# A change to a kernel

A Trainium2 kernel in raw Bass. Each change is traced through the code before it is run; then its result is given, and at the end why.

## The inputs

The reference program's inputs, by name, type and shape:

~~~text
x: float32 [2, 512, 128]
ctx_1024: float32 [2, 77, 128]
L0_attn_w_q: float32 [128, 64]
L0_attn_w_k: float32 [128, 64]
L0_attn_w_v1: float32 [128, 64]
L0_attn_w_v2: float32 [64, 128]
L0_xattn_Wq: float32 [128, 128]
L0_xattn_bq: float32 [128]
L0_xattn_Wk: float32 [128, 128]
L0_xattn_bk: float32 [128]
L0_xattn_Wv: float32 [128, 128]
L0_xattn_bv: float32 [128]
L0_xattn_Wp: float32 [128, 128]
L0_xattn_bp: float32 [128]
L0_ffn_rw1: float32 [128, 128]
L0_ffn_rb1: float32 [128]
L0_ffn_rw2: float32 [128, 8]
L0_ffn_rb2: float32 [8]
L0_ffn_ew1: float32 [8, 128, 256]
L0_ffn_eb1: float32 [8, 256]
L0_ffn_ew2: float32 [8, 256, 128]
L0_ffn_eb2: float32 [8, 128]
~~~

## The kernel

This version passes the check below.

~~~python
import concourse.bass as bass
from concourse import mybir
B, S, D = 2, 512, 128
P = 128
NT = S // P
KD = 64
TC = 77
NH, HD = 16, 8
HG = 4
NG = NH // HG
GR = HG * HD
REPS = 3
QR = REPS * GR
MR = 2 * HG
GK = HG * TC
NC = 3
CR = -(-GK // NC)
CROWS = [min(CR, GK - c * CR) for c in range(NC)]
NE, FH, TOPK = 8, 256, 2
FC = FH // P
NU = NE * FC
EPS = 1e-5
MASKED = -3.0e38
S1_ORDER = ("S00 S01 M00 P10 T00 M01 S10 S02 A00 M10 T01 M02 S11 S03 A01 R00 T10 M11 T02 M03 R01 S12 "
            "A10 A02 T11 M12 T03 R02 S13 R10 A11 A03 M13 R03 T12 N00 N01 R11 A12 N02 X01 T13 R12 L00 A13 R13 L01 "
            "N10 N11 N12 X11 L02")
NS = 3
C_ID, C_CAUSAL, C_HMASK, C_VMASK, C_IOTA = 0, 128, 256, 260, 272
C_PICK = 280
C_END = 288
X_WQ, X_WK, X_WV, X_WP = 0, 384, 768, 896
X_BQ, X_BV, X_BP, X_END = 1024, 1028, 1156, 1284
F_RW1, F_RW2, F_RB1, F_EB1, F_RB2, F_END = 0, 128, 136, 137, 153, 161
def schedule():
    out = []
    def add(b, *steps):
        for step in steps:
            name, _, i = step.partition(":")
            out.append((name, b, int(i or 0)))
    def tile1(k, b, n, what):
        steps = {"S": ("scores1",), "M": ("rowmax1", "exp1"), "T": ("probs_T", "probs_copy"),
                 "A": ("attend1",), "R": ("rowinv", "residual1", "stats1")}[what]
        add(b, *(f"{s}:{n}" for s in steps))
    units = [(b, j) for b in range(B) for j in range(NG)]
    def unit(k, name, i=0, per=1):
        if 0 <= k < len(units):
            b, j = units[k]
            out.append((name, b, per * j + i))
    def slot(k):
        unit(k - 1, "keyscores2", 0, NC)
        unit(k + 1, "scores2", 0, NT)
        unit(k - 1, "exp2", 0, NC)
        unit(k + 1, "rowmax2", 0, NT)
        unit(k - 1, "keyscores2", 1, NC)
        unit(k + 1, "scores2", 1, NT)
        unit(k - 1, "exp2", 1, NC)
        unit(k + 1, "rowmax2", 1, NT)
        unit(k, "maxima_T")
        unit(k, "maxima_row")
        unit(k + 2, "query")
        unit(k + 2, "query_hi")
        unit(k + 1, "scores2", 2, NT)
        unit(k - 1, "keyscores2", 2, NC)
        unit(k + 2, "query_lo")
        unit(k + 1, "rowmax2", 2, NT)
        unit(k - 1, "exp2", 2, NC)
        unit(k + 1, "scores2", 3, NT)
        unit(k + 1, "rowmax2", 3, NT)
        unit(k + 1, "max_split")
    add(0, "norm1:0", "norm1:1", "context_T", "context_copy", "keys", "keys_hi", "values",)
    add(0, "x_T:0", "x_copy:0")
    add(1, "norm1:1")
    add(0, "keys_lo", "value_rows", "project1", "g_copy", "val_copy")
    add(1, "keys", "keys_hi", "keys_lo", "values", "value_rows")
    for what in S1_ORDER.split():
        kind, b, n = what[0], int(what[1]), int(what[2])
        if kind == "P":
            add(b, "x_T:0", "x_copy:0", "project1", "g_copy", "val_copy")
        elif kind == "N":
            add(b, f"norm2:{n}")
        elif kind == "X":
            add(b, "x_T:1", "x_copy:1")
        elif kind == "L":
            slot(n - 2)
        else:
            tile1(0, b, n, kind)
    def attend2(b, *parts):
        add(b, *(f"attend2:{p}" for p in parts))
    for k in range(1, len(units) + 1):
        slot(k)
        if k == 5:
            attend2(0, 0, 1)
        if k == 6:
            attend2(0, 2)
            add(0, "den_copy")
            attend2(0, 3)
        if k == 7:
            attend2(0, 4)
            add(0, "den_T", "den_inverse")
            attend2(0, 5)
            add(0, "num_copy")
    add(0, "den_back", "y_scale")
    attend2(1, 0)
    add(0, "project", "residual2", "norm3:0", "norm3:1", "norm3:2")
    attend2(1, 1, 2)
    add(1, "den_copy")
    attend2(1, 3, 4, 5)
    add(1, "num_copy")
    def finish2(b):
        yield ["den_T", "den_inverse"]
        yield ["den_back", "y_scale"]
        yield ["project", "residual2"]
        for part in range(3):
            yield [f"norm3:{part}"]
    def experts(b):
        yield ["t_T:2", "t_copy:2", "router", "router_silu", "t_lo"]
        yield ["hidden:0", "silu:0", "logits", "top2:0", "tanh"]
        yield ["hidden:1", "silu:1", "top2:1"]
        yield ["hidden:2", "weights_T", "silu:2", "weights_copy", "weights_split"]
        yield ["weight_row:0", "scale:0"]
        for u in range(NU):
            step = []
            if u + 1 < NU:
                if (u + 1) % FC == 0:
                    step.append(f"weight_row:{(u + 1) // FC}")
                step.append(f"scale:{u + 1}")
            if 3 <= u + 2 < NU:
                step += [f"hidden:{u + 2}", f"silu:{u + 2}"]
            step.append(f"expert:{u}")
            yield step
        yield ["y_copy", "finish", "add_rows"]
    first = list(experts(0))
    second = list(finish2(1)) + list(experts(1))
    for n in range(max(len(first), len(second))):
        for b, steps in ((0, first), (1, second)):
            if n < len(steps):
                add(b, *steps[n])
    return out
def uses(steps, kinds):
    count, use = [0] * B, {}
    for step, b, i in steps:
        if step in kinds:
            use[step, b, i] = count[b]
            count[b] += 1
    return use
def decoder_block(nc, x, ctx, consts, self_w, cross_w, bk_row, ffn_w, eb2, ew1, ew2, out):
    f32, f32r, bf16, u32, i32 = (mybir.dt.float32, mybir.dt.float32r, mybir.dt.bfloat16,
                                 mybir.dt.uint32, mybir.dt.int32)
    ALU, ACT, AX = mybir.AluOpType, mybir.ActivationFunctionType, mybir.AxisListType
    def sb(name, shape, dt=f32):
        return nc.alloc_sbuf_tensor(name, shape, dt)
    def sb2(name, shape, dt=f32):
        return [sb(f"{name}{b}", shape, dt) for b in range(B)]
    def sem(name):
        return nc.alloc_semaphore(name)
    def sem2(name):
        return [sem(f"{name}{b}") for b in range(B)]
    def r(ap):
        return ap.bitcast(f32r)
    x_sb = sb2("x_sb", [P, NT, D])
    cst = sb("cst", [P, C_END])
    ident = cst[:, C_ID:C_ID + P]
    ident_b = sb("ident_b", [P, P], bf16)
    causal_b = sb("causal_b", [P, P], bf16)
    selfw = sb("selfw", [KD, 4 * P])
    crossw = sb("crossw", [P, X_END])
    bkrow = sb("bkrow", [1, NG * QR + TC])
    ffnw = sb("ffnw", [P, F_END])
    eb2_sb = sb("eb2_sb", [NE, D])
    ctx_sb = sb("ctx_sb", [TC, B, D])
    w1_sb = sb("w1_sb", [P, NE, FH])
    w2_sb = sb("w2_sb", [P, NE, FC, D])
    w1_hi = sb("w1_hi", [P, NE, FH])
    w1_lo = sb("w1_lo", [P, NE, FH])
    stats = sb("stats", [P, 3, B, NT, 6])
    meanvar = sb("meanvar", [P, 3, B, NT, 2])
    ln_var = sb("ln_var", [P, 3, B, NT])
    ln_half = sb("ln_half", [P, 3, B, NT], i32)
    ln_root = sb("ln_root", [P, 3, 4, B, NT], i32)
    ln_tmp = sb("ln_tmp", [P, 3, 6, B, NT])
    xn = sb2("xn", [P, NT, D])
    a_sb = sb("a_sb", [P, P])
    w12 = sb("w12", [P, P])
    xT = sb2("xT", [P, S])
    gT = sb2("gT", [P, S])
    val = sb2("val", [P, NT, D])
    negmax = sb("negmax", [P, B, NT])
    rowsum = sb("rowsum", [P, B, NT])
    rowinv_sb = sb("rowinv", [P, B, NT])
    prob = [[sb(f"prob{b}_{i}", [P, (i + 1) * P]) for i in range(NT)] for b in range(B)]
    probT = [[sb(f"probT{b}_{i}", [P, (i + 1) * P]) for i in range(NT)] for b in range(B)]
    x1 = sb2("x1", [P, NT, D])
    x1b = sb2("x1b", [P, NT, D])
    ctxT = sb("ctxT", [P, B, HG, TC])
    k_split = sb2("k_split", [QR + MR, NG, TC])
    k_diag = sb2("k_diag", [QR + MR, NG, GK])
    v_rows = sb2("v_rows", [CR, NC, D])
    v_diag = sb2("v_diag", [CR, NC, D])
    ones_diag = sb("ones_diag", [CR, NC, GR])
    q_split = [[sb(f"q_split{b}_{j}", [QR + MR, S]) for j in range(NG)] for b in range(B)]
    max2 = sb("max2", [P, B, NG, NT, HG])
    max2_split = sb("max2_split", [P, B, NG, NT, MR])
    prob2 = [[sb(f"prob2_{b}_{n}", [P, S]) for n in range(NG * NC)] for b in range(B)]
    den_inv = sb("den_inv", [P, B, NT, NH])
    den_sb = [prob[b][NT - 1] for b in range(B)]
    num_sb = [probT[b][NT - 1] for b in range(B)]
    den_inv8, yT = val, gT
    x2 = x1b
    res = x_sb
    tT_hi = sb2("tT_hi", [P, S])
    tT_lo = sb2("tT_lo", [P, S])
    logits = sb("logits", [P, B, NT, NE])
    top8 = sb("top8", [P, B, NT, 8])
    top8_at = sb("top8_at", [P, B, NT, 8], u32)
    top_at = sb("top_at", [P, B, NT, TOPK])
    gap = sb("gap", [P, B, NT])
    gap_tanh = sb("gap_tanh", [P, B, NT])
    w_top = sb("w_top", [P, B, TOPK, NT])
    w_hot = sb("w_hot", [P, B, TOPK, NT, NE])
    w_part = sb("w_part", [P, B, TOPK, NT, NE])
    w_all = sb("w_all", [P, B, NT, NE])
    wT_split = sb2("wT_split", [32 + NE, S])
    pick = sb("pick", [32 + NE, NE])
    tT = [prob2[b][0] for b in range(B)]
    routT = [prob2[b][1] for b in range(B)]
    y_sb = [prob2[b][2] for b in range(B)]
    hid = [prob2[b][3:3 + NS] for b in range(B)]
    hidw = [prob2[b][3 + NS:3 + 2 * NS] for b in range(B)]
    wT = [prob2[b][3 + 2 * NS] for b in range(B)]
    out_sb = x1
    bank = [[nc.alloc_psum_tensor(f"bank{b}_{n}", [P, 512], f32) for n in range(4)] for b in range(B)]
    T, U, V, W = ([bank[b][n] for b in range(B)] for n in range(4))
    d_const, d_self, d_ctx, d_cross, d_bk, d_ffn, d_eb2, d_ew1, d_ew2, d_out = (
        sem(n) for n in ("d_const", "d_self", "d_ctx", "d_cross", "d_bk", "d_ffn", "d_eb2", "d_ew1",
                         "d_ew2", "d_out"))
    d_x = sem2("d_x")
    dve_step, pool_step, mask_ready, aw_mm, aw_ready, ctxT_mm, ctxT_ready, ones_ready, pick_ready, w1_ready = (
        sem(n) for n in ("dve_step", "pool_step", "mask_ready", "aw_mm", "aw_ready", "ctxT_mm",
                         "ctxT_ready", "ones_ready", "pick_ready", "w1_ready"))
    norm_ready, norm_T_mm, norm_T_ready = (sem2(n) for n in ("norm_ready", "norm_T_mm", "norm_T_ready"))
    g_mm, g_ready, v_mm, v_ready = (sem2(n) for n in ("g_mm", "g_ready", "v_mm", "v_ready"))
    k_mm, k_hi, k_lo, k_ready = (sem2(n) for n in ("k_mm", "k_hi", "k_lo", "k_ready"))
    v2_mm, v2_rows, v2_ready = (sem2(n) for n in ("v2_mm", "v2_rows", "v2_ready"))
    s_mm, s_max, p_ready = (sem2(n) for n in ("s_mm", "s_max", "p_ready"))
    pT_mm, pT_ready, o_mm, x1_ready, x1b_ready = (
        sem2(n) for n in ("pT_mm", "pT_ready", "o_mm", "x1_ready", "x1b_ready"))
    inv_ready, stat_ready, aggr_ready = (sem2(n) for n in ("inv_ready", "stat_ready", "aggr_ready"))
    q_mm, q_hi, vw_read = (sem2(n) for n in ("q_mm", "q_hi", "vw_read"))
    s2_mm, m_split, tu_mm, tu_read = (sem2(n) for n in ("s2_mm", "m_split", "tu_mm", "tu_read"))
    den_mm, num_mm, den_ready, num_ready, dT_mm, dinv_ready, rT_mm, yT_ready, wp_mm, x2_ready = (
        sem2(n) for n in ("den_mm", "num_mm", "den_ready", "num_ready", "dT_mm", "dinv_ready", "rT_mm", "yT_ready",
                          "wp_mm", "x2_ready"))
    res_ready, tT_hi_ready, tT_lo_ready, hid_mm, rout_ready, lg_mm, lg_ready, gap_ready, tanh_ready = (
        sem2(n) for n in ("res_ready", "tT_hi_ready", "tT_lo_ready", "hid_mm", "rout_ready", "lg_mm",
                          "lg_ready", "gap_ready", "tanh_ready"))
    w_ready, wT_mm, wT_full, wT_hi, wT_lo = (
        sem2(n) for n in ("w_ready", "wT_mm", "wT_full", "wT_hi", "wT_lo"))
    wb_mm, z_mm, silu_ready, hidw_ready, e_mm, y_ready, yo_mm, out_ready = (
        sem2(n) for n in ("wb_mm", "z_mm", "silu_ready", "hidw_ready", "e_mm", "y_ready", "yo_mm",
                          "out_ready"))
    SCHEDULE = schedule()
    vw_use = uses(SCHEDULE, ("query", "scores2"))
    tu_use = {at: n + 1 for at, n in uses(SCHEDULE, ("maxima_T", "keyscores2")).items()}
    x_rows = x.rearrange("b (t p) d -> p b t d", p=P)
    out_rows = out.rearrange("b (t p) d -> p b t d", p=P)
    with nc.Block() as block:
        @block.sync
        def _(sp):
            sp.dma_start(x_sb[0][:, :, :], x_rows[:, 0]).then_inc(d_x[0], 16)
            sp.dma_start(cst[:, :], consts).then_inc(d_const, 16)
            sp.dma_start(x_sb[1][:, :, :], x_rows[:, 1]).then_inc(d_x[1], 16)
            sp.dma_start(w1_sb[:, :, :], ew1.rearrange("e d h -> d e h")).then_inc(d_ew1, 16)
            sp.dma_start(ffnw[:, :], ffn_w).then_inc(d_ffn, 16)
            sp.dma_start(eb2_sb[:, :], eb2).then_inc(d_eb2, 16)
            for b in range(B):
                sp.wait_ge(out_ready[b], 1)
                sp.dma_start(out_rows[:, b], out_sb[b][:, :, :]).then_inc(d_out, 16)
            sp.wait_ge(d_out, 16 * B)
        @block.gpsimd
        def _(pool):
            g = nc.gpsimd
            steps = [0]
            def link(ins):
                steps[0] += 1
                ins.then_inc(pool_step, 1)
                pool.wait_ge(pool_step, steps[0])
            for b in range(B):
                link(g.memset(k_split[b][QR:QR + MR, :, :], 1.0))
            for b in range(B):
                link(g.memset(wT_split[b][:, :], 0.0))
            pool.wait_ge(d_const, 16)
            g.tensor_copy(ident_b[:, :], ident).then_inc(mask_ready, 1)
            g.tensor_copy(causal_b[:, :], cst[:, C_CAUSAL:C_CAUSAL + P]).then_inc(mask_ready, 1)
            vmask = cst[0:CR, C_VMASK:C_VMASK + NC * HG]
            g.tensor_copy(ones_diag[:, :, :].rearrange("p c (h d) -> p (c h) d", d=HD),
                          vmask.unsqueeze(2).broadcast_to([CR, NC * HG, HD])).then_inc(ones_ready, 1)
            hmask = cst[0:QR + MR, C_HMASK:C_HMASK + HG]
            for b in range(B):
                pool.wait_ge(k_lo[b], 1)
                for j in range(NG):
                    g.tensor_tensor(
                        r(k_diag[b][:, j, :]).rearrange("p (h t) -> p h t", h=HG),
                        k_split[b][:, j, :].unsqueeze(1).broadcast_to([QR + MR, HG, TC]),
                        hmask.unsqueeze(2).broadcast_to([QR + MR, HG, TC]), ALU.mult).then_inc(k_ready[b], 1)
            for b in range(B):
                for c in range(NC):
                    k = CROWS[c]
                    pool.wait_ge(v2_rows[b], c + 1)
                    g.tensor_tensor(
                        v_diag[b][0:k, c, :].rearrange("p (j h d) -> p j h d", j=NG, h=HG),
                        v_rows[b][0:k, c, :].rearrange("p (j h d) -> p j h d", j=NG, h=HG),
                        vmask[0:k, c * HG:(c + 1) * HG].unsqueeze(1).unsqueeze(3)
                        .broadcast_to([k, NG, HG, HD]), ALU.mult).then_inc(v2_ready[b], 1)
            g.tensor_copy(r(pick[:, :]), cst[0:32 + NE, C_PICK:C_PICK + NE]).then_inc(pick_ready, 1)
            pool.wait_ge(d_ew1, 16)
            for e in range(NE):
                link(g.tensor_copy(r(w1_hi[:, e, :]), w1_sb[:, e, :]))
                g.tensor_tensor(r(w1_lo[:, e, :]), w1_sb[:, e, :], w1_hi[:, e, :],
                                ALU.subtract).then_inc(w1_ready, 1)
                if e % 4 == 3:
                    b = e // 4
                    pool.wait_ge(x1_ready[b], NT)
                    g.tensor_tensor(x1b[b][:, :, :], x1[b][:, :, :],
                                    crossw[:, X_BP:X_BP + D].unsqueeze(1).broadcast_to([P, NT, D]),
                                    ALU.add).then_inc(x1b_ready[b], 1)
            for b in range(B):
                pool.wait_ge(norm_ready[b], 3 * NT)
                g.tensor_tensor(res[b][:, :, :], x2[b][:, :, :], xn[b][:, :, :], ALU.add).then_inc(res_ready[b], 1)
        @block.scalar
        def _(act):
            a = nc.scalar
            act.dma_start(selfw[:, :], self_w).then_inc(d_self, 16)
            act.dma_start(ctx_sb[:, :, :], ctx.rearrange("b t d -> t b d")).then_inc(d_ctx, 16)
            act.dma_start(crossw[:, :], cross_w).then_inc(d_cross, 16)
            act.dma_start(bkrow[:, :], bk_row).then_inc(d_bk, 16)
            act.dma_start(w2_sb[:, :, :, :], ew2.rearrange("e (c h) d -> h e c d", h=P)).then_inc(d_ew2, 16)
            act.wait_ge(aw_mm, 1)
            a.activation(a_sb[:, :], T[1][:, 0:P], ACT.Copy, scale=float(KD) ** -0.5).then_inc(aw_ready, 1)
            a.activation(w12[:, :], T[1][:, P:2 * P], ACT.Copy).then_inc(aw_ready, 1)
            def x_copy(b, stage):
                act.wait_ge(norm_T_mm[b], stage + 1)
                a.activation(xT[b][:, :], T[b][:, :], ACT.Copy).then_inc(norm_T_ready[b], 1)
            def context_copy(b, _):
                act.wait_ge(ctxT_mm, 1)
                for n in range(B):
                    a.activation(ctxT[:, n, :, :], W[0][:, n * TC:(n + 1) * TC].unsqueeze(1)
                                 .broadcast_to([P, HG, TC]), ACT.Copy).then_inc(ctxT_ready, 1)
            def g_copy(b, _):
                act.wait_ge(g_mm[b], 1)
                a.activation(gT[b][:, :], T[b][:, :], ACT.Copy).then_inc(g_ready[b], 1)
            def keys_hi(b, _):
                act.wait_ge(k_mm[b], 1)
                a.activation(r(k_split[b][0:QR, :, :]),
                             W[b][0:QR, 0:GK].rearrange("p (j t) -> p j t", j=NG), ACT.Copy).then_inc(k_hi[b], 1)
            def exp1(b, n):
                i = NT - 1 - n
                act.wait_ge(s_max[b], n + 1)
                a.activation(prob[b][i][:, :], (V, U)[n % 2][b][:, 0:(i + 1) * P], ACT.Exp,
                             bias=negmax[:, b, i:i + 1], accum_out=rowsum[:, b, i:i + 1]).then_inc(p_ready[b], 1)
            def probs_copy(b, n):
                i = NT - 1 - n
                act.wait_ge(pT_mm[b], n + 1)
                a.activation(probT[b][i][:, :], W[b][:, 0:(i + 1) * P], ACT.Copy).then_inc(pT_ready[b], 1)
            def query_hi(b, j):
                act.wait_ge(q_mm[b], j + 1)
                a.activation(r(q_split[b][j][0:QR, :]), (V, W)[vw_use["query", b, j] % 2][b][0:QR, :],
                             ACT.Identity, bias=crossw[0:QR, X_BQ + j:X_BQ + j + 1]).then_inc(q_hi[b], 1)
            def maxima_row(b, j):
                n = tu_use["maxima_T", b, j]
                act.wait_ge(tu_mm[b], n)
                a.activation(r(q_split[b][j][QR:QR + MR, :]), (T, U)[n % 2][b][0:MR, :],
                             ACT.Copy).then_inc(tu_read[b], 1)
            def exp2(b, at):
                n, c = tu_use["keyscores2", b, at], at % NC
                act.wait_ge(tu_mm[b], n)
                a.activation(prob2[b][at][0:CROWS[c], :], (T, U)[n % 2][b][0:CROWS[c], :],
                             ACT.Exp, scale=float(HD) ** -0.5).then_inc(tu_read[b], 1)
            def den_copy(b, _):
                act.wait_ge(den_mm[b], 1)
                a.activation(den_sb[b][:, :], W[b][:, :], ACT.Copy).then_inc(den_ready[b], 1)
            def num_copy(b, _):
                act.wait_ge(num_mm[b], 1)
                a.activation(num_sb[b][:, :], V[b][:, :], ACT.Copy).then_inc(num_ready[b], 1)
            def t_copy(b, stage):
                act.wait_ge(norm_T_mm[b], stage + 1)
                a.activation(tT[b][:, :], T[b][:, :], ACT.Copy).then_inc(norm_T_ready[b], 1)
                a.activation(r(tT_hi[b][:, :]), T[b][:, :], ACT.Copy).then_inc(tT_hi_ready[b], 1)
            def router_silu(b, _):
                act.wait_ge(d_ffn, 16)
                act.wait_ge(hid_mm[b], 1)
                a.activation(routT[b][:, :], U[b][:, :], ACT.Silu,
                             bias=ffnw[:, F_RB1:F_RB1 + 1]).then_inc(rout_ready[b], 1)
            def tanh(b, _):
                act.wait_ge(gap_ready[b], 1)
                a.activation(gap_tanh[:, b, :], gap[:, b, :], ACT.Tanh, scale=0.5).then_inc(tanh_ready[b], 1)
            def weights_copy(b, _):
                act.wait_ge(wT_mm[b], 1)
                a.activation(wT[b][0:NE, :], V[b][0:NE, :], ACT.Copy).then_inc(wT_full[b], 1)
            def silu(b, u):
                act.wait_ge(z_mm[b], u + 1)
                if u >= NS:
                    act.wait_ge(hidw_ready[b], u - NS + 1)
                a.activation(hid[b][u % NS][:, :], (T, U)[u % 2][b][:, :], ACT.Silu,
                             bias=ffnw[:, F_EB1 + u:F_EB1 + u + 1]).then_inc(silu_ready[b], 1)
            def y_copy(b, _):
                act.wait_ge(e_mm[b], NU)
                a.activation(y_sb[b][:, :], W[b][:, :], ACT.Copy).then_inc(y_ready[b], 1)
            parts = dict(x_copy=x_copy, context_copy=context_copy, g_copy=g_copy, keys_hi=keys_hi, exp1=exp1,
                         probs_copy=probs_copy, query_hi=query_hi, maxima_row=maxima_row, exp2=exp2,
                         den_copy=den_copy, num_copy=num_copy, t_copy=t_copy, router_silu=router_silu,
                         tanh=tanh, weights_copy=weights_copy, silu=silu, y_copy=y_copy)
            for step, b, i in SCHEDULE:
                if step in parts:
                    parts[step](b, i)
        @block.vector
        def _(dve):
            v = nc.vector
            steps = [0]
            def mark(ins):
                steps[0] += 1
                ins.then_inc(dve_step, 1)
            def link(ins):
                mark(ins)
                dve.wait_ge(dve_step, steps[0])
            def row_stats(stage, b, t, src):
                v.bn_stats(stats[:, stage, b, t, :], src[:, t, :]).then_inc(stat_ready[b], 1)
            def reciprocal_root(stage, b, part):
                var, half, root = ln_var[:, stage, b], ln_half[:, stage, b], ln_root[:, stage, :, b]
                if part == 0:
                    link(v.tensor_scalar(var, meanvar[:, stage, b, :, 1], EPS, None, ALU.add))
                    link(v.tensor_scalar(half, var.bitcast(i32), 1, None, ALU.arith_shift_right))
                    link(v.tensor_scalar(root[:, 0], half, -1.0, float(0x5f3759df), ALU.mult, ALU.add))
                for k in ((0,), (1, 2))[part]:
                    y0, y1 = root[:, k].bitcast(f32), root[:, k + 1].bitcast(f32)
                    h0, h1 = ln_tmp[:, stage, 2 * k, b], ln_tmp[:, stage, 2 * k + 1, b]
                    link(v.scalar_tensor_tensor(h0, y0, -0.5, y0, ALU.mult, ALU.mult))
                    link(v.tensor_tensor(h1, h0, var, ALU.mult))
                    link(v.scalar_tensor_tensor(y1, h1, 1.5, y0, ALU.add, ALU.mult))
            def row_aggregates(stage, b):
                dve.wait_ge(stat_ready[b], NT * (stage + 1))
                for t in range(NT):
                    v.bn_aggr(meanvar[:, stage, b, t, :], stats[:, stage, b, t, :]).then_inc(aggr_ready[b], 1)
                dve.wait_ge(aggr_ready[b], NT * (stage + 1))
            def normalise(stage, b, src):
                if stage > 0:
                    dve.wait_ge(norm_T_mm[b], stage)
                for t in range(NT):
                    v.tensor_scalar(xn[b][:, t, :], src[:, t, :], meanvar[:, stage, b, t, 0:1],
                                    ln_root[:, stage, 3, b, t:t + 1].bitcast(f32), ALU.subtract,
                                    ALU.mult).then_inc(norm_ready[b], 1)
            def norm1(b, part):
                if part == 0:
                    for n in range(B):
                        dve.wait_ge(d_x[n], 16)
                        for t in range(NT):
                            row_stats(0, n, t, x_sb[n])
                    for n in range(B):
                        row_aggregates(0, n)
                    for k in range(2):
                        reciprocal_root(0, slice(0, B), k)
                else:
                    normalise(0, b, x_sb[b])
            def norm2(b, part):
                if part == 0:
                    row_aggregates(1, b)
                if part < 2:
                    reciprocal_root(1, b, part)
                else:
                    normalise(1, b, x1[b])
            def norm3(b, part):
                if part == 0:
                    dve.wait_ge(x2_ready[b], 1)
                    for t in range(NT):
                        row_stats(2, b, t, x2[b])
                    row_aggregates(2, b)
                if part < 2:
                    reciprocal_root(2, b, part)
                else:
                    normalise(2, b, x2[b])
            def val_copy(b, _):
                dve.wait_ge(v_mm[b], 1)
                v.tensor_copy(val[b][:, :, :], U[b][:, :].rearrange("p (t d) -> p t d", d=D)
                              ).then_inc(v_ready[b], 1)
            def keys_lo(b, _):
                dve.wait_ge(k_hi[b], 1)
                v.tensor_tensor(r(k_split[b][2 * GR:QR, :, :]),
                                W[b][2 * GR:QR, 0:GK].rearrange("p (j t) -> p j t", j=NG),
                                k_split[b][2 * GR:QR, :, :], ALU.subtract).then_inc(k_lo[b], 1)
            def value_rows(b, _):
                dve.wait_ge(d_cross, 16)
                dve.wait_ge(v2_mm[b], 1)
                for c in range(NC):
                    k = CROWS[c]
                    v.tensor_tensor(v_rows[b][0:k, c, :], V[b][0:k, c * D:(c + 1) * D],
                                    crossw[0:k, X_BV:X_BV + D], ALU.add).then_inc(v2_rows[b], 1)
            def rowmax1(b, n):
                i = NT - 1 - n
                dve.wait_ge(s_mm[b], n + 1)
                v.tensor_reduce(negmax[:, b, i:i + 1], (V, U)[n % 2][b][:, 0:(i + 1) * P], AX.X, ALU.max,
                                negate=True).then_inc(s_max[b], 1)
            def rowinv(b, n):
                i = NT - 1 - n
                dve.wait_ge(p_ready[b], n + 1)
                v.reciprocal(rowinv_sb[:, b, i:i + 1], rowsum[:, b, i:i + 1]).then_inc(inv_ready[b], 1)
            def residual1(b, n):
                i = NT - 1 - n
                dve.wait_ge(inv_ready[b], n + 1)
                dve.wait_ge(o_mm[b], n + 1)
                v.scalar_tensor_tensor(x1[b][:, i, :], T[b][:, i * P:(i + 1) * P],
                                       rowinv_sb[:, b, i:i + 1], x_sb[b][:, i, :], ALU.mult,
                                       ALU.add).then_inc(x1_ready[b], 1)
            def stats1(b, n):
                dve.wait_ge(x1_ready[b], n + 1)
                row_stats(1, b, NT - 1 - n, x1[b])
            def query_lo(b, j):
                dve.wait_ge(q_hi[b], j + 1)
                v.scalar_tensor_tensor(r(q_split[b][j][GR:2 * GR, :]),
                                       (V, W)[vw_use["query", b, j] % 2][b][GR:2 * GR, :],
                                       crossw[GR:2 * GR, X_BQ + j:X_BQ + j + 1],
                                       q_split[b][j][GR:2 * GR, :], ALU.add, ALU.subtract
                                       ).then_inc(vw_read[b], 1)
            def rowmax2(b, at):
                n, j, i = vw_use["scores2", b, at], at // NT, at % NT
                dve.wait_ge(s2_mm[b], at + 1)
                v.tensor_reduce(max2[:, b, j, i, :],
                                (V, W)[n % 2][b][:, 0:GK].rearrange("p (h t) -> p h t", h=HG), AX.X,
                                ALU.max, negate=True).then_inc(vw_read[b], 1)
            def max_split(b, j):
                dve.wait_ge(vw_read[b], vw_use["scores2", b, NT * j + NT - 1] + 1)
                hi, lo = max2_split[:, b, j, :, 0:HG], max2_split[:, b, j, :, HG:MR]
                link(v.tensor_copy(r(hi), max2[:, b, j, :, :]))
                v.tensor_tensor(r(lo), max2[:, b, j, :, :], hi, ALU.subtract).then_inc(m_split[b], 1)
            def den_inverse(b, _):
                dve.wait_ge(dT_mm[b], 1)
                link(v.reciprocal(den_inv[:, b, :, :],
                                  W[b][:, :].rearrange("p (t h d) -> p t h d", t=NT, d=HD)[:, :, :, 0]))
                v.tensor_copy(den_inv8[b][:, :, :].rearrange("p t (h d) -> p t h d", d=HD),
                              den_inv[:, b, :, :].unsqueeze(3).broadcast_to([P, NT, NH, HD])
                              ).then_inc(dinv_ready[b], 1)
            def y_scale(b, _):
                dve.wait_ge(rT_mm[b], 1)
                dve.wait_ge(num_ready[b], 1)
                v.tensor_tensor(yT[b][:, :], num_sb[b][:, :], W[b][:, :], ALU.mult).then_inc(yT_ready[b], 1)
            def residual2(b, _):
                dve.wait_ge(wp_mm[b], 1)
                dve.wait_ge(x1b_ready[b], 1)
                v.tensor_tensor(x2[b][:, :, :], x1b[b][:, :, :],
                                V[b][:, :].rearrange("p (t d) -> p t d", d=D), ALU.add).then_inc(x2_ready[b], 1)
            def t_lo(b, _):
                dve.wait_ge(tT_hi_ready[b], 1)
                v.tensor_tensor(r(tT_lo[b][:, :]), T[b][:, :], tT_hi[b][:, :],
                                ALU.subtract).then_inc(tT_lo_ready[b], 1)
            def top2(b, part):
                lg = logits[:, b]
                if part == 0:
                    dve.wait_ge(d_ffn, 16)
                    dve.wait_ge(lg_mm[b], 1)
                    link(v.tensor_tensor(lg, V[b][:, 0:NT * NE].rearrange("p (t e) -> p t e", e=NE),
                                         ffnw[:, F_RB2:F_RB2 + NE].unsqueeze(1).broadcast_to([P, NT, NE]),
                                         ALU.add))
                    for t in range(NT):
                        mark(v.max(top8[:, b, t, :], lg[:, t, :]))
                    dve.wait_ge(dve_step, steps[0])
                    v.tensor_tensor(gap[:, b, :], top8[:, b, :, 1], top8[:, b, :, 0],
                                    ALU.subtract).then_inc(gap_ready[b], 1)
                    for t in range(NT):
                        mark(v.max_index(top8_at[:, b, t, :], top8[:, b, t, :], lg[:, t, :]))
                    dve.wait_ge(dve_step, steps[0])
                    mark(v.tensor_copy(top_at[:, b, :, :], top8_at[:, b, :, 0:TOPK]))
                    return
                dve.wait_ge(dve_step, steps[0])
                for k in range(TOPK):
                    mark(v.tensor_tensor(w_hot[:, b, k], cst[:, C_IOTA:C_IOTA + NE].unsqueeze(1)
                                         .broadcast_to([P, NT, NE]),
                                         top_at[:, b, :, k].unsqueeze(2).broadcast_to([P, NT, NE]),
                                         ALU.is_equal))
                dve.wait_ge(tanh_ready[b], 1)
                for k in range(TOPK):
                    mark(v.tensor_scalar(w_top[:, b, k, :], gap_tanh[:, b, :], (-0.5, 0.5)[k], 0.5,
                                         ALU.mult, ALU.add))
                dve.wait_ge(dve_step, steps[0])
                for k in range(TOPK):
                    mark(v.tensor_tensor(w_part[:, b, k], w_hot[:, b, k],
                                         w_top[:, b, k, :].unsqueeze(2).broadcast_to([P, NT, NE]), ALU.mult))
                dve.wait_ge(dve_step, steps[0])
                v.tensor_tensor(w_all[:, b], w_part[:, b, 0], w_part[:, b, 1], ALU.add).then_inc(w_ready[b], 1)
            def weights_split(b, _):
                dve.wait_ge(wT_full[b], 1)
                v.tensor_copy(r(wT_split[b][0:NE, :]), V[b][0:NE, :]).then_inc(wT_hi[b], 1)
                dve.wait_ge(wT_hi[b], 1)
                v.tensor_tensor(r(wT_split[b][32:32 + NE, :]), V[b][0:NE, :], wT_split[b][0:NE, :],
                                ALU.subtract).then_inc(wT_lo[b], 1)
            def scale(b, u):
                dve.wait_ge(silu_ready[b], u + 1)
                dve.wait_ge(wb_mm[b], u // FC + 1)
                if u >= NS:
                    dve.wait_ge(e_mm[b], u - NS + 1)
                v.tensor_tensor(hidw[b][u % NS][:, :], hid[b][u % NS][:, :], V[b][:, :],
                                ALU.mult).then_inc(hidw_ready[b], 1)
            def add_rows(b, _):
                dve.wait_ge(yo_mm[b], 1)
                dve.wait_ge(res_ready[b], 1)
                v.tensor_tensor(out_sb[b][:, :, :], res[b][:, :, :],
                                T[b][:, :].rearrange("p (t d) -> p t d", d=D), ALU.add).then_inc(out_ready[b], 1)
            parts = dict(norm1=norm1, norm2=norm2, norm3=norm3, val_copy=val_copy, keys_lo=keys_lo,
                         value_rows=value_rows, rowmax1=rowmax1, rowinv=rowinv, residual1=residual1,
                         stats1=stats1, query_lo=query_lo, rowmax2=rowmax2, max_split=max_split,
                         den_inverse=den_inverse, y_scale=y_scale, residual2=residual2, t_lo=t_lo,
                         top2=top2, weights_split=weights_split, scale=scale, add_rows=add_rows)
            for step, b, i in SCHEDULE:
                if step in parts:
                    parts[step](b, i)
        @block.tensor
        def _(pe):
            mm, tr = nc.tensor.matmul, nc.tensor.transpose
            def cols(i):
                return slice(i * P, (i + 1) * P)
            pe.wait_ge(d_self, 16)
            mm(T[1][:, 0:P], selfw[:, 0:P], selfw[:, P:2 * P], start=True, stop=True)
            mm(T[1][:, P:2 * P], selfw[:, 2 * P:3 * P], selfw[:, 3 * P:4 * P], start=True,
               stop=True).then_inc(aw_mm, 1)
            pe.wait_ge(d_const, 16)
            def x_T(b, stage):
                if stage == 0 and b == 1:
                    pe.wait_ge(aw_ready, 2)
                if stage == 1:
                    pe.wait_ge(x1_ready[b], NT)
                for t in range(NT):
                    pe.wait_ge(norm_ready[b], NT * stage + t + 1)
                    last = tr(T[b][:, cols(t)], xn[b][:, t, :], ident)
                last.then_inc(norm_T_mm[b], 1)
            def context_T(b, _):
                pe.wait_ge(d_ctx, 16)
                for n in range(B):
                    last = tr(W[0][:, n * TC:(n + 1) * TC], ctx_sb[:, n, :], ident[0:TC, 0:TC])
                last.then_inc(ctxT_mm, 1)
            def project1(b, _):
                pe.wait_ge(aw_ready, 2)
                pe.wait_ge(norm_T_ready[b], 1)
                mm(T[b][:, :], a_sb[:, :], xT[b][:, :], start=True, stop=True).then_inc(g_mm[b], 1)
                for t in range(NT):
                    last = mm(U[b][:, cols(t)], xT[b][:, cols(t)], w12[:, :], start=True, stop=True)
                last.then_inc(v_mm[b], 1)
            def keys(b, _):
                pe.wait_ge(d_cross, 16)
                pe.wait_ge(d_bk, 16)
                pe.wait_ge(ctxT_ready, B)
                for j in range(NG):
                    k_out = W[b][0:QR, j * TC:(j + 1) * TC]
                    mm(k_out, crossw[:, X_WK + j * QR:X_WK + (j + 1) * QR], ctxT[:, b, 0, :], start=True,
                       stop=False)
                    last = mm(k_out, bkrow[0:1, j * QR:(j + 1) * QR], bkrow[0:1, NG * QR:NG * QR + TC],
                              start=False, stop=True)
                last.then_inc(k_mm[b], 1)
            def values(b, _):
                flat = ctxT[:, b, :, :].rearrange("p h t -> p (h t)")
                for c in range(NC):
                    last = mm(V[b][0:CROWS[c], cols(c)], flat[:, c * CR:c * CR + CROWS[c]],
                              crossw[:, X_WV:X_WV + D], start=True, stop=True)
                last.then_inc(v2_mm[b], 1)
            def scores1(b, n):
                i = NT - 1 - n
                if n == 0:
                    pe.wait_ge(mask_ready, 2)
                    pe.wait_ge(g_ready[b], 1)
                    pe.wait_ge(v2_rows[b], NC)
                elif n == 1:
                    pe.wait_ge(v_ready[b], 1)
                else:
                    pe.wait_ge(p_ready[b], n - 1)
                sc = (V, U)[n % 2][b]
                mm(sc[:, 0:(i + 1) * P], gT[b][:, cols(i)], xT[b][:, 0:(i + 1) * P], start=True, stop=False)
                mm(sc[:, cols(i)], ident_b[:, :], causal_b[:, :], start=False, stop=True).then_inc(s_mm[b], 1)
            def probs_T(b, n):
                i = NT - 1 - n
                pe.wait_ge(p_ready[b], n + 1)
                if n > 0:
                    pe.wait_ge(pT_ready[b], n)
                else:
                    pe.wait_ge(k_lo[b], 1)
                for k in range(i + 1):
                    last = tr(W[b][:, cols(k)], prob[b][i][:, cols(k)], ident)
                last.then_inc(pT_mm[b], 1)
            def attend1(b, n):
                i = NT - 1 - n
                if n == 0:
                    pe.wait_ge(g_ready[b], 1)
                else:
                    pe.wait_ge(x1_ready[b], n)
                pe.wait_ge(pT_ready[b], n + 1)
                for k in range(i + 1):
                    last = mm(T[b][:, cols(i)], probT[b][i][:, cols(k)], val[b][:, k, :],
                              start=(k == 0), stop=(k == i))
                last.then_inc(o_mm[b], 1)
            def query(b, j):
                n = vw_use["query", b, j]
                if n >= 2:
                    pe.wait_ge(vw_read[b], n - 1)
                elif n == 0:
                    pe.wait_ge(p_ready[b], NT)
                    pe.wait_ge(norm_T_ready[b], 2)
                else:
                    pe.wait_ge(pT_ready[b], NT)
                mm((V, W)[n % 2][b][0:QR, :], crossw[:, X_WQ + j * QR:X_WQ + (j + 1) * QR], xT[b][:, :],
                   start=True, stop=True).then_inc(q_mm[b], 1)
            def scores2(b, at):
                n, j, i = vw_use["scores2", b, at], at // NT, at % NT
                pe.wait_ge(vw_read[b], vw_use["query", b, j] + 1)
                pe.wait_ge(vw_read[b], n - 1)
                pe.wait_ge(k_ready[b], j + 1)
                mm((V, W)[n % 2][b][:, 0:GK], r(q_split[b][j][0:QR, cols(i)]), r(k_diag[b][0:QR, j, :]),
                   start=True, stop=True).then_inc(s2_mm[b], 1)
            def maxima_T(b, j):
                n = tu_use["maxima_T", b, j]
                pe.wait_ge(m_split[b], j + 1)
                if n >= 3:
                    pe.wait_ge(tu_read[b], n - 2)
                for i in range(NT):
                    last = tr((T, U)[n % 2][b][0:MR, cols(i)], max2_split[:, b, j, i, :], ident)
                last.then_inc(tu_mm[b], 1)
            def keyscores2(b, at):
                n, j, c = tu_use["keyscores2", b, at], at // NC, at % NC
                if n >= 3:
                    pe.wait_ge(tu_read[b], n - 2)
                pe.wait_ge(tu_read[b], tu_use["maxima_T", b, j])
                mm((T, U)[n % 2][b][0:CROWS[c], :], r(k_diag[b][:, j, c * CR:c * CR + CROWS[c]]),
                   r(q_split[b][j][:, :]), start=True, stop=True).then_inc(tu_mm[b], 1)
            def attend2(b, part):
                c, dst = part % NC, (W, V)[part // NC]
                if part == 0:
                    pe.wait_ge(ones_ready, 1)
                    pe.wait_ge(vw_read[b], NG + NG * NT)
                    pe.wait_ge(tu_read[b], NG + NG * NC)
                if part == NC:
                    pe.wait_ge(v2_ready[b], NC)
                k = CROWS[c]
                for j in range(NG):
                    lhsT = v_diag[b][0:k, c, j * GR:(j + 1) * GR] if dst is V else ones_diag[0:k, c, :]
                    last = mm(dst[b][j * GR:(j + 1) * GR, :], lhsT, prob2[b][j * NC + c][0:k, :],
                              start=(c == 0), stop=(c == NC - 1), tile_position=(0, j * GR))
                if c == NC - 1:
                    last.then_inc((den_mm, num_mm)[part // NC][b], 1)
            def den_T(b, _):
                pe.wait_ge(den_ready[b], 1)
                for i in range(NT):
                    last = tr(W[b][:, cols(i)], den_sb[b][:, cols(i)], ident)
                last.then_inc(dT_mm[b], 1)
            def den_back(b, _):
                pe.wait_ge(dinv_ready[b], 1)
                for i in range(NT):
                    last = tr(W[b][:, cols(i)], den_inv8[b][:, i, :], ident)
                last.then_inc(rT_mm[b], 1)
            def project(b, _):
                pe.wait_ge(yT_ready[b], 1)
                for i in range(NT):
                    last = mm(V[b][:, cols(i)], yT[b][:, cols(i)], crossw[:, X_WP:X_WP + D], start=True,
                              stop=True)
                last.then_inc(wp_mm[b], 1)
            def router(b, _):
                pe.wait_ge(d_ffn, 16)
                pe.wait_ge(norm_T_ready[b], 3)
                mm(U[b][:, :], ffnw[:, F_RW1:F_RW1 + P], tT[b][:, :], start=True, stop=True).then_inc(hid_mm[b], 1)
            def logits_(b, _):
                pe.wait_ge(rout_ready[b], 1)
                pe.wait_ge(x2_ready[b], 1)
                for t in range(NT):
                    last = mm(V[b][:, t * NE:(t + 1) * NE], routT[b][:, cols(t)], ffnw[:, F_RW2:F_RW2 + NE],
                              start=True, stop=True)
                last.then_inc(lg_mm[b], 1)
            def weights_T(b, _):
                pe.wait_ge(w_ready[b], 1)
                for t in range(NT):
                    last = tr(V[b][0:NE, cols(t)], w_all[:, b, t, :], ident)
                last.then_inc(wT_mm[b], 1)
            def hidden(b, u):
                e, c = u // FC, u % FC
                h = slice(c * P, (c + 1) * P)
                if u == 0:
                    pe.wait_ge(tT_lo_ready[b], 1)
                elif u == 1:
                    pe.wait_ge(rout_ready[b], 1)
                else:
                    pe.wait_ge(silu_ready[b], u - 1)
                pe.wait_ge(w1_ready, e + 1)
                z = (T, U)[u % 2][b][:, :]
                mm(z, r(w1_hi[:, e, h]), r(tT_hi[b][:, :]), start=True, stop=False)
                mm(z, r(w1_lo[:, e, h]), r(tT_hi[b][:, :]), start=False, stop=False)
                mm(z, r(w1_hi[:, e, h]), r(tT_lo[b][:, :]), start=False, stop=True).then_inc(z_mm[b], 1)
            def weight_row(b, e):
                if e == 0:
                    pe.wait_ge(pick_ready, 1)
                    pe.wait_ge(wT_lo[b], 1)
                    pe.wait_ge(d_eb2, 16)
                    mm(W[b][:, :], eb2_sb[:, :], wT[b][0:NE, :], start=True, stop=False)
                else:
                    pe.wait_ge(hidw_ready[b], FC * e)
                mm(V[b][:, :], r(pick[:, e:e + 1]).broadcast_to([32 + NE, P]), r(wT_split[b][:, :]), start=True,
                   stop=True).then_inc(wb_mm[b], 1)
            def expert(b, u):
                e, c = u // FC, u % FC
                pe.wait_ge(d_ew2, 16)
                pe.wait_ge(hidw_ready[b], u + 1)
                mm(W[b][:, :], w2_sb[:, e, c, :], hidw[b][u % NS][:, :], start=False,
                   stop=(u == NU - 1)).then_inc(e_mm[b], 1)
            def finish(b, _):
                pe.wait_ge(y_ready[b], 1)
                for i in range(NT):
                    last = tr(T[b][:, cols(i)], y_sb[b][:, cols(i)], ident)
                last.then_inc(yo_mm[b], 1)
            parts = dict(x_T=x_T, t_T=x_T, context_T=context_T, project1=project1, keys=keys,
                         values=values, scores1=scores1, probs_T=probs_T, attend1=attend1, query=query,
                         scores2=scores2, maxima_T=maxima_T, keyscores2=keyscores2, attend2=attend2,
                         den_T=den_T, den_back=den_back, project=project, router=router, logits=logits_,
                         weights_T=weights_T, hidden=hidden, weight_row=weight_row, expert=expert,
                         finish=finish)
            for step, b, i in SCHEDULE:
                if step in parts:
                    parts[step](b, i)
def kernel(**inputs):
    import numpy as np
    import concourse.bacc as bacc
    from concourse.bass_utils import run_bass_kernel_spmd
    a = {k: np.ascontiguousarray(v) for k, v in inputs.items()}
    row = np.arange(P)
    causal = np.where(row[None, :] > row[:, None], MASKED, 0.0)
    hrow = np.where(row < QR, (row % GR) // HD, (row - QR) % HG)
    hmask = hrow[:, None] == np.arange(HG)[None, :]
    pair = np.arange(NC)[None, :] * CR + row[:, None]
    vmask = ((pair // TC)[:, :, None] == np.arange(HG)[None, None, :]).reshape(P, NC * HG)
    iota = np.tile(np.arange(NE)[None, :], (P, 1))
    pick = (row % 32)[:, None] == np.arange(NE)[None, :]
    consts = np.concatenate([np.eye(P), causal, hmask, vmask, iota, pick], 1).astype(np.float32)
    def rep(w):
        parts = [w[..., j * GR:(j + 1) * GR] for j in range(NG) for _ in range(REPS)]
        return np.concatenate(parts, -1)
    def across(v):
        return np.tile(v[None, :], (P, 1))
    self_w = np.concatenate([a["L0_attn_w_q"].T, a["L0_attn_w_k"].T, a["L0_attn_w_v1"].T,
                             a["L0_attn_w_v2"]], 1)
    bq = np.concatenate([rep(a["L0_xattn_bq"]).reshape(NG, QR).T, np.zeros((P - QR, NG), np.float32)], 0)
    cross_w = np.concatenate([rep(a["L0_xattn_Wq"].T), rep(a["L0_xattn_Wk"].T), a["L0_xattn_Wv"].T,
                              a["L0_xattn_Wp"].T, bq, across(a["L0_xattn_bv"]), across(a["L0_xattn_bp"])], 1)
    bk_row = np.concatenate([rep(a["L0_xattn_bk"]), np.ones(TC, np.float32)])[None, :]
    ffn_w = np.concatenate([a["L0_ffn_rw1"], a["L0_ffn_rw2"], a["L0_ffn_rb1"][:, None],
                            a["L0_ffn_eb1"].reshape(NU, P).T, across(a["L0_ffn_rb2"])], 1)
    arrays = {"x": a["x"], "ctx": a["ctx_1024"], "consts": consts, "self_w": self_w, "cross_w": cross_w,
              "bk_row": bk_row, "ffn_w": ffn_w, "eb2": a["L0_ffn_eb2"], "ew1": a["L0_ffn_ew1"],
              "ew2": a["L0_ffn_ew2"]}
    arrays = {k: np.ascontiguousarray(v) for k, v in arrays.items()}
    nc = bacc.Bacc("TRN2", target_bir_lowering=False, num_devices=1)
    aps = [nc.dram_tensor(f"in_{k}", v.shape, mybir.dt.float32, kind="ExternalInput").ap()
           for k, v in arrays.items()]
    out = nc.dram_tensor("out", (B, S, D), mybir.dt.float32, kind="ExternalOutput").ap()
    decoder_block(nc, *aps, out)
    result = run_bass_kernel_spmd(nc, [{f"in_{k}": v for k, v in arrays.items()}], core_ids=[0])
    return result.results[0]["out"]
~~~

## The check

Each version is built for the chip and then run in the instruction-level simulator with its race detector on. The run must end, and the outputs must be finite and agree with the reference within bounds. A version can fail by a data race, a semaphore race, a deadlock, NaN or inf, wrong values, a read of memory that it has not written, or a refusal by the build. The simulator fills memory that was never written with NaN and refuses most reads of bytes that still belong to an earlier tile.

## Change 1, to the kernel above

~~~diff
--- before.py
+++ after.py
@@ -21,9 +21,13 @@
 NU = NE * FC
 EPS = 1e-5
 MASKED = -3.0e38
-S1_ORDER = ("S00 S01 M00 P10 T00 M01 S10 S02 A00 M10 T01 M02 S11 S03 A01 R00 T10 M11 T02 M03 R01 S12 "
-            "A10 A02 T11 M12 T03 R02 S13 R10 A11 A03 M13 R03 T12 N00 N01 R11 A12 N02 X01 T13 R12 L00 A13 R13 L01 "
-            "N10 N11 N12 X11 L02")
+S1_ORDER = """S00 S01 M00 P10 M01 T00 A00 S02 T01 R00 M02 S10 A01 S03 R01 T02 M10 M03 A02 S11 T03 T10 R02 M11 A03
+ A10 S12 T11 R03 N00 M12 R10 N01 A11 S13 T12 R11 N02 M13 X01 A12 L00 T13 R12 L01 A13 R13 L02 N10 L03 N11 N12 X11"""
+GROUP_ORDER = "00 01 02 10 03 11 12 13"
+PARTS2 = dict(a=["attend2:0"], b=["attend2:1"], c=["attend2:2", "den_copy"], d=["attend2:3"], e=["attend2:4"],
+              f=["attend2:5", "num_copy"], T=["den_T", "den_inverse"], K=["den_back", "y_scale"],
+              P=["project", "residual2"], N=["norm3:0", "norm3:1"], M=["norm3:2"])
+TAIL_FILL = {6: "a0 b0", 7: "c0 d0 e0 T0", 8: "f0 K0 a1 b1 P0 N0 c1 d1 e1 M0 f1"}
 NS = 3
 C_ID, C_CAUSAL, C_HMASK, C_VMASK, C_IOTA = 0, 128, 256, 260, 272
 C_PICK = 280
@@ -41,37 +45,34 @@
         steps = {"S": ("scores1",), "M": ("rowmax1", "exp1"), "T": ("probs_T", "probs_copy"),
                  "A": ("attend1",), "R": ("rowinv", "residual1", "stats1")}[what]
         add(b, *(f"{s}:{n}" for s in steps))
-    units = [(b, j) for b in range(B) for j in range(NG)]
+    units = [(int(u[0]), int(u[1])) for u in GROUP_ORDER.split()]
     def unit(k, name, i=0, per=1):
         if 0 <= k < len(units):
             b, j = units[k]
             out.append((name, b, per * j + i))
     def slot(k):
-        unit(k - 1, "keyscores2", 0, NC)
-        unit(k + 1, "scores2", 0, NT)
-        unit(k - 1, "exp2", 0, NC)
-        unit(k + 1, "rowmax2", 0, NT)
-        unit(k - 1, "keyscores2", 1, NC)
-        unit(k + 1, "scores2", 1, NT)
-        unit(k - 1, "exp2", 1, NC)
-        unit(k + 1, "rowmax2", 1, NT)
+        def scores(i):
+            unit(k + 1, "scores2", i, NT)
+            unit(k + 1, "rowmax2", i, NT)
+        def probs(c):
+            unit(k - 1, "keyscores2", c, NC)
+            unit(k - 1, "exp2", c, NC)
+        probs(0)
+        scores(0)
+        probs(1)
         unit(k, "maxima_T")
         unit(k, "maxima_row")
-        unit(k + 2, "query")
-        unit(k + 2, "query_hi")
-        unit(k + 1, "scores2", 2, NT)
-        unit(k - 1, "keyscores2", 2, NC)
-        unit(k + 2, "query_lo")
-        unit(k + 1, "rowmax2", 2, NT)
-        unit(k - 1, "exp2", 2, NC)
-        unit(k + 1, "scores2", 3, NT)
-        unit(k + 1, "rowmax2", 3, NT)
+        scores(1)
+        scores(2)
+        probs(2)
+        scores(3)
         unit(k + 1, "max_split")
-    add(0, "norm1:0", "norm1:1", "context_T", "context_copy", "keys", "keys_hi", "values",)
-    add(0, "x_T:0", "x_copy:0")
-    add(1, "norm1:1")
-    add(0, "keys_lo", "value_rows", "project1", "g_copy", "val_copy")
-    add(1, "keys", "keys_hi", "keys_lo", "values", "value_rows")
+        for name in ("query", "query_hi", "query_lo"):
+            unit(k + 3, name)
+    add(0, "norm1:0", "norm1:1", "context_T", "context_copy", "keys", "keys_hi", "values")
+    add(1, "norm1:1", "keys", "keys_hi")
+    add(0, "x_T:0", "x_copy:0", "keys_lo", "value_rows", "project1", "g_copy", "val_copy")
+    add(1, "keys_lo", "values", "value_rows")
     for what in S1_ORDER.split():
         kind, b, n = what[0], int(what[1]), int(what[2])
         if kind == "P":
@@ -81,31 +82,13 @@
         elif kind == "X":
             add(b, "x_T:1", "x_copy:1")
         elif kind == "L":
-            slot(n - 2)
+            slot(n - 3)
         else:
             tile1(0, b, n, kind)
-    def attend2(b, *parts):
-        add(b, *(f"attend2:{p}" for p in parts))
     for k in range(1, len(units) + 1):
         slot(k)
-        if k == 5:
-            attend2(0, 0, 1)
-        if k == 6:
-            attend2(0, 2)
-            add(0, "den_copy")
-            attend2(0, 3)
-        if k == 7:
-            attend2(0, 4)
-            add(0, "den_T", "den_inverse")
-            attend2(0, 5)
-            add(0, "num_copy")
-    add(0, "den_back", "y_scale")
-    attend2(1, 0)
-    add(0, "project", "residual2", "norm3:0", "norm3:1", "norm3:2")
-    attend2(1, 1, 2)
-    add(1, "den_copy")
-    attend2(1, 3, 4, 5)
-    add(1, "num_copy")
+        for step in TAIL_FILL.get(k, "").split():
+            add(int(step[-1]), *PARTS2[step[:-1]])
     def finish2(b):
         yield ["den_T", "den_inverse"]
         yield ["den_back", "y_scale"]
@@ -269,6 +252,7 @@
             sp.dma_start(x_sb[0][:, :, :], x_rows[:, 0]).then_inc(d_x[0], 16)
             sp.dma_start(cst[:, :], consts).then_inc(d_const, 16)
             sp.dma_start(x_sb[1][:, :, :], x_rows[:, 1]).then_inc(d_x[1], 16)
+            sp.dma_start(bkrow[:, :], bk_row).then_inc(d_bk, 16)
             sp.dma_start(w1_sb[:, :, :], ew1.rearrange("e d h -> d e h")).then_inc(d_ew1, 16)
             sp.dma_start(ffnw[:, :], ffn_w).then_inc(d_ffn, 16)
             sp.dma_start(eb2_sb[:, :], eb2).then_inc(d_eb2, 16)
@@ -332,7 +316,6 @@
             act.dma_start(selfw[:, :], self_w).then_inc(d_self, 16)
             act.dma_start(ctx_sb[:, :, :], ctx.rearrange("b t d -> t b d")).then_inc(d_ctx, 16)
             act.dma_start(crossw[:, :], cross_w).then_inc(d_cross, 16)
-            act.dma_start(bkrow[:, :], bk_row).then_inc(d_bk, 16)
             act.dma_start(w2_sb[:, :, :, :], ew2.rearrange("e (c h) d -> h e c d", h=P)).then_inc(d_ew2, 16)
             act.wait_ge(aw_mm, 1)
             a.activation(a_sb[:, :], T[1][:, 0:P], ACT.Copy, scale=float(KD) ** -0.5).then_inc(aw_ready, 1)
~~~

### Trace

1. The diff, in order.
 - `S1_ORDER` is rewritten. It reorders the tile steps of both batches, adds an `L03`, and ends `... R13 L02 N10 L03 N11 N12 X11`. Banks T, U, V, W of both batches and the stage-1 semaphores are touched.
 - `GROUP_ORDER`, `PARTS2` and `TAIL_FILL` are new. The unit order becomes 00 01 02 10 03 11 12 13.
 - `slot` is rebuilt. Scores and rowmax, and keyscores and exp, come in adjacent pairs, and the query steps move to the end of the slot and use `unit(k + 3, name)` in place of `k + 2`. This touches `vw_use`, `tu_use`, `q_mm`, `q_hi` and `vw_read`.
 - The opening adds reorder `keys`, `values`, `norm1` and `x_T`.
 - `slot(n - 2)` becomes `slot(n - 3)`, and the attend2 calls go through `TAIL_FILL`.
 - The `bkrow` load moves from the scalar queue to the sync queue.

2. The `bkrow` move. The load still carries `.then_inc(d_bk, 16)`, and its only reader is `keys`, which has `pe.wait_ge(d_bk, 16)`. It is the sole increment of `d_bk`. The Trainium skill on DMA says the full 16 means that all data landed, whichever queue issued the load. This closes.

3. Opening order.
 - PE: context_T, keys 0, values 0, keys 1, x_T(0,0), project1 0, values 1.
 - ACT: context_copy, keys_hi 0, keys_hi 1, x_copy 0, g_copy 0.
 - DVE: norm1:0, both normalise calls, keys_lo 0, value_rows 0, val_copy 0, keys_lo 1, value_rows 1.
 - Does keys 0 overwrite W[0] before the context copies have read it? `pe.wait_ge(ctxT_ready, B)` needs both copies, so no.
 - Does keys 1 meet anything in W[1]? The bank is first used there, and its next writer, `probs_T` with n = 0, waits `k_lo[b]` at 1.
 - No wait here needs a later entry of the waiting engine's own queue.

4. Stage-1 order, first trips. S00 waits g_ready[0] and v2_rows[0] at 3; S01 waits v_ready[0]; P10 issues x_T(1,0) into T[1] after `aw_ready` reaches 2. M01 now stands before T00, which swaps the ACT order to exp1(0,1), then probs_copy(0,0). Each wait counts its own semaphore: p_ready[0] comes from exp1 in order n, pT_ready[0] from probs_copy in order n. S02 waits p_ready[0] at 1 for bank V, and S03 waits it at 2 for bank U. A00 waits pT_ready[0] at 1, whose probs_copy is ahead in the list. Batch 1 has S12 after M10 and S13 after M11, as p_ready[1] at 1 and at 2 require. X01 follows R03 and N02, so x1_ready[0] = 4 and norm_ready[0] = 8 are both reachable.

5. Use counts per batch. `uses` counts query and scores2 in list order. The DVE increments `vw_read` in `query_lo` and `rowmax2`. In the new slot each rowmax2 directly follows its scores2, and each query_lo follows its query before any other user, so the DVE order equals the count order. Within each batch GROUP_ORDER keeps j rising: batch 0 is 0,1,2,3 and batch 1 is 0,1,2,3. `q_hi[b] >= j + 1` and `m_split[b] >= j + 1` therefore keep their meaning.

6. Slots entered from S1_ORDER, with `slot(n - 3)`.
 - L00 is slot(-3). Only unit 0 = (0,0) is in range, through `unit(k + 3, name)`. It has batch-0 use n = 0, so it waits p_ready[0] at 4 and norm_T_ready[0] at 2. X01 stands before L00 and gives the second norm_T_ready[0]. It closes.
 - L01 is slot(-2): query of unit 1 = (0,1), n = 1, waiting pT_ready[0] at 4; T03 is earlier. It closes.
 - L02 is slot(-1): scores2 of unit 0 with uses 2 to 5, max_split, and then the query of unit 2 = (0,2), n = 6, waiting vw_read[0] at 5. Four rowmax2 plus two query_lo give 6 by then. It closes.
 - L03 is slot(0): scores2 of unit 1, maxima_T of unit 0, then the query of unit 3. GROUP_ORDER index 3 is "10", so this is batch 1, j = 0.

7. Is the stage-1 normalised input of batch 1 available to that query? The first use in batch 1 is n = 0, so the branch taken is `pe.wait_ge(p_ready[b], NT)` and `pe.wait_ge(norm_T_ready[b], 2)` with b = 1. The increments of norm_T_ready[1] come from `x_copy` and, much later, from `t_copy`. P10 emits x_copy(1,0), giving 1. The second is x_copy(1,1), emitted only by `X11`, which is the last token of S1_ORDER, after L03.

8. Could x_copy(1,1) run ahead of the query? It has `act.wait_ge(norm_T_mm[b], stage + 1)`, so it needs norm_T_mm[1] at 2. That increment is on the last transpose of `x_T(1, 1)`, a TensorE instruction emitted by X11. In the TensorE program, built by `for step, b, i in SCHEDULE`, this transpose stands behind the query of slot(0). The wait is in that stream before the matmul, and each engine has one instruction stream with its own program counter; the only reordering that the Trainium skill on TensorE gives is LDWEIGHTS pulled ahead, while MATMULs stay in program order, and a transpose is a MATMUL. So the transpose is not reached.

9. The cycle: TensorE stands at norm_T_ready[1] >= 2 with value 1; ACT would supply the 2 only after norm_T_mm[1] = 2; that comes from TensorE behind its own wait. ACT meanwhile meets query_hi(1,0), waiting q_mm[1] at 1, which the same stalled query supplies. DVE meets query_lo(1,0) on q_hi[1] at 1, so N11 and N12, which stand behind L03 in its list, do not run either. Nothing releases any of the three.

10. Is the stop reached before any race? Steps 2 to 6 found no unordered access up to L03. The first use of U[0] by maxima_T, tu use 1, comes through m_split[0] and earlier query waits on p_ready[0] at 4, so exp1 is done with U. The TAIL_FILL order lies past the stall and is not reached.

11. Weighing: the stall is fixed by list order, so it holds on every schedule, and nothing else was found before it. Forecast: the kernel hangs with TensorE on norm_T_ready[1] at 1 of 2, at the first query of batch 1.

Verdict before the run: it deadlocks (chance of passing: 2 in 100).

### Result

The version deadlocked.

~~~text
DeadlockException: Deadlock detected!
simulate(): machine quiescent with 30 timeline(s) still parked — deadlock:
  core 0 I-1241: parked on SemWait { wait: SyncWait { sync_type: semaphore, id: 127, ant_name: Some("norm_T_ready1"), wait_mode: sem_ge_imm, wait_value: Some(2), wait_reg: None }, receive_overhead_ns: 29 }
  core 0 I-131: parked on SemWait { wait: SyncWait { sync_type: semaphore, id: 122, ant_name: Some("norm_ready0"), wait_mode: sem_ge_imm, wait_value: Some(12), wait_reg: None }, receive_overhead_ns: 35 }
  core 0 I-201: parked on SemWait { wait: SyncWait { sync_type: semaphore, id: 173, ant_name: Some("q_mm1"), wait_mode: sem_ge_imm, wait_value: Some(1), wait_reg: None }, receive_overhead_ns: 8 }
[cut]
~~~

## Trying a fix

Steps 7 to 9 of the trace found this fault: I-1241, parked on norm_T_ready1 for 2, matches the first batch-1 query in L03, ahead of X11. The q_mm1 wait for 1 is query_hi behind it. The list is cut after three waits. L03 must follow X11.

~~~diff
--- before.py
+++ after.py
@@ -23,5 +23,5 @@
 MASKED = -3.0e38
 S1_ORDER = """S00 S01 M00 P10 M01 T00 A00 S02 T01 R00 M02 S10 A01 S03 R01 T02 M10 M03 A02 S11 T03 T10 R02 M11 A03
- A10 S12 T11 R03 N00 M12 R10 N01 A11 S13 T12 R11 N02 M13 X01 A12 L00 T13 R12 L01 A13 R13 L02 N10 L03 N11 N12 X11"""
+ A10 S12 T11 R03 N00 M12 R10 N01 A11 S13 T12 R11 N02 M13 X01 A12 L00 T13 R12 L01 A13 R13 L02 N10 N11 N12 X11 L03"""
 GROUP_ORDER = "00 01 02 10 03 11 12 13"
 PARTS2 = dict(a=["attend2:0"], b=["attend2:1"], c=["attend2:2", "den_copy"], d=["attend2:3"], e=["attend2:4"],
~~~

With X11 ahead of L03, x_T(1, 1) and its x_copy raise norm_T_ready[1] to 2 before the query needs it. The tail then becomes reachable. Recounted, each batch has 20 V/W uses and 16 T/U uses, matching the waits of attend2 part 0. In batch 1, V/W use 1 is scores2, whose write to W is covered by the pT_ready wait of 4 in attend1. An overlooked hazard in TAIL_FILL is the remaining risk. Chance of passing: 91 in 100.

The patched version passed the check.

The run confirms that `X11` ahead of `L03` removes the deadlock and that the `TAIL_FILL` order behind it passes the check; the patched version was not run on a chip. The patch cures the fault, adds no wait and keeps the rest of the change. It gives up the placing of `slot(0)` between `N10` and `N11`: its batch-0 steps now queue behind batch 1's last normalisation and transposes as well.

## Why change 1 failed

The rule is from the code: a wait cannot stand ahead, on one engine, of the instruction that leads to its increment. In the original kernel batch 1's first query came in `slot(2)`, after all of `S1_ORDER`, so `X11` was always ahead of it.

A chip would hang too: the Trainium skill gives each engine one instruction stream and names unsatisfiable semaphore waits as a cause of hangs.

The trace in hindsight. Steps 6 to 9 decided it, and they hold. Step 10 left the `TAIL_FILL` order untraced beyond the stall; the patched version's pass shows that this order runs clean in the simulator, which settles nothing about the chip.

To carry over. When a rewritten schedule issues a step further ahead or reorders the batches, work out which batch each early slot touches, and check that no wait's increment depends on an instruction that stands later in the waiting engine's own list.
